# A change to a kernel

A Trainium2 kernel in raw Bass. Each change is traced through the code before it is run; then its result is given, and at the end why.

## The inputs

The reference program's inputs, by name, type and shape:

~~~text
x: float32 [4, 256, 256]
ctx_512: float32 [4, 256, 64]
mask_SxS2_bk1: bool [256, 256]
mask_BxS2_bf0: bool [4, 256]
g_xattn: float32 [2]
g_ffn: float32 [2]
L0_xattn_Wq: float32 [64, 64]
L0_xattn_Wk: float32 [64, 64]
L0_xattn_gamma_raw: float32 []
L0_ffn_gate_up_proj: float32 [4, 256, 512]
L0_ffn_down_proj: float32 [4, 256, 256]
L1_xattn_Wq: float32 [64, 64]
L1_xattn_bq: float32 [64]
L1_xattn_Wk: float32 [64, 64]
L1_xattn_bk: float32 [64]
L1_ffn_gate_w: float32 [256, 64]
L1_ffn_w_gate: float32 [64, 256, 96]
L1_ffn_w_up: float32 [64, 256, 96]
L1_ffn_w_down: float32 [64, 96, 256]
~~~

## The kernel

This version passes the check below. Parts that the changes do not touch are left out, as marked.

~~~python
from contextlib import ExitStack
import concourse.bass as bass
from concourse import mybir
F32 = mybir.dt.float32
U8 = mybir.dt.uint8
BF16 = mybir.dt.bfloat16
F16 = mybir.dt.float16
I32 = mybir.dt.int32
U32 = mybir.dt.uint32
ALU = mybir.AluOpType
ACT = mybir.ActivationFunctionType
P = 128
# ... lines 13 to 15 left out
TOP_K_EXPERTS = 8
MASKED = -1e35
FLOOR = -1e30
REMOVED = -3e38
N_BANKS = 8
BANK = 512
PHASES = 2
CAP = 96
# ... lines 24 to 36 stand in the diff
    C = ctx_in.shape[2]
    NT = B * S // P
    HB = S // P
    NE0, _, GU = gate_up.shape
    I0 = GU // 2
    KC = D // P
    IC = I0 // P
    T = B * S
# ... lines 45 to 48 left out
    ROUNDS = -(-TOPK // 8)
# ... lines 50 to 55 left out
    REGION = -(-(T // PHASES) // CAP) * CAP
    NP = NE // 2
    PAIRS = PHASES * NP
    UNITS = 2 * PAIRS
    HT = NT // PHASES
# ... lines 61 to 70 left out
    Y_MAIN, Y_OVER = NP * 2 * CAP, (-(-(T * TOP_K_EXPERTS) // CAP // 2) * 2 + 2) * CAP
    y_dram = nc.dram_tensor("expert_y", [2 * Y_MAIN + Y_OVER, D], F32, kind="Internal").ap()
    def y_row(p):
        return Y_OVER + pair_of_experts(p) * 2 * CAP + (0 if p < NP else Y_MAIN)
    with ExitStack() as stack:
        def sb(name, shape, dt=F32):
            return stack.enter_context(nc.sbuf_tensor(name, shape, dt))
        def sem(name):
            return stack.enter_context(nc.semaphore(name))
        ident = sb("ident", [P, P])
        xs = sb("xs", [P, NT, D])
# ... lines 82 to 88 left out
        sim = sb("sim", [P, NT, S])
        work = sb("work", [P, NT, S])
        top8 = sb("top8", [P, NT, ROUNDS, 8])
        adj = sb("adj", [P, NT, S])
        scores = sb("scores", [P, NT, S])
        x3 = scores
        mask_s8 = sb("mask_s8", [P, HB, S], U8)
        mask_b8 = sb("mask_b8", [P, B, S], U8)
        pen_s = sb("pen_s", [P, HB, S])
        pen_b = sb("pen_b", [P, B, S])
        pen = sb("pen", [P, NT, S])
# ... lines 100 to 113 left out
        xn = sb("xn", [P, NT, D])
# ... lines 115 to 128 left out
        logits = sb("logits", [P, NT, NE])
        logits_left = sb("logits_left", [P, NT, NE])
# ... lines 131 to 138 left out
        before = sb("before", [P, P], BF16)
# ... lines 140 to 144 left out
        place8 = sb("place8", [P, NT, TOP_K_EXPERTS])
        place_at = sb("place_at", [P, NT, TOP_K_EXPERTS], U32)
        x_rows = sb("x_rows", [P, NT, D])
        empty_rows = sb("empty_rows", [P, 2 * D])
        pick_w = sb("pick_w", [P, NT, TOP_K_EXPERTS])
        n_over = sb("n_over", [P, NR])
        n_over_i = sb("n_over_i", [P, 2, NR], I32)
# ... lines 152 to 154 left out
        region_id = sb("region_id", [P, NR])
        over_y_row = sb("over_y_row", [P, NR])
        pick_over = sb("pick_over", [P, NT, TOP_K_EXPERTS])
        pick_pair = sb("pick_pair", [P, NT, TOP_K_EXPERTS])
# ... lines 159 to 164 stand in the diff
        over_list = sb("over_list", [1, 3, P], I32)
        over_total = sb("over_total", [1, 4], I32)
        def flat(home):
            return home[:].rearrange("p t s -> p (t s)")
        WG, WD = 2 * KC * 2 * I1, 2 * D
        wgu_own = sb("wgu", [P, 1, 7 * WG])
        wd_own = sb("wd", [P, 1, 3 * WD])
        homes = [flat(t) for t in (base, adj, sim, xn, pen, y0_t, xs)]
        wgu_at = [flat(wgu_own)[:, n * WG:(n + 1) * WG] for n in range(7)]
        for home in homes:
            wgu_at += [home[:, n * WG:(n + 1) * WG] for n in range(2)]
        proj_flat, pen_b_flat, wd_flat, ctx_flat = flat(proj_rows), flat(pen_b), flat(wd_own), flat(ctx_rows)
        in_home = [home[0:I1, 2 * WG:2 * WG + WD] for home in homes]
        wd_at = [proj_flat[0:I1, n * WD:(n + 1) * WD] for n in range(8)] + [wd_flat[0:I1, n * WD:(n + 1) * WD] for n in range(3)]
        wd_at += [ctx_flat[0:I1, 0:WD], in_home[0], in_home[1], in_home[2]]
        wd_at += [in_home[3], in_home[4], pen_b_flat[0:I1, 0:WD], in_home[5], pen_b_flat[0:I1, WD:2 * WD], in_home[6]]
        wgu = [w.rearrange("p (h k n) -> p h k n", h=2, k=KC) for w in wgu_at]
        wd = [w.rearrange("p (h d) -> p h d", h=2) for w in wd_at]
# ... lines 183 to 194 stand in the diff
            return over_home[:, cut[-2]:cut[-1]]
        over_x_row = over_buffer(D)[0:CAP]
        over_x_t = over_buffer(KC * CAP).rearrange("p (k c) -> p k c", k=KC)
        over_wgu = over_buffer(KC * 2 * I1).rearrange("p (k n) -> p k n", k=KC)
        over_wd = over_buffer(D)[0:I1]
        over_silu, over_h = over_buffer(CAP)[0:I1], over_buffer(CAP)[0:I1]
        over_y = over_buffer(D)[0:CAP]
        picked_part = over_buffer(TOP_K_EXPERTS * NE).rearrange("p (k n) -> p k n", k=TOP_K_EXPERTS)
        psum = stack.enter_context(nc.psum_tensor("psum", [P, N_BANKS, BANK], F32))
        ld = {n: sem("ld_" + n) for n in ("x", "ctx", "w", "bias", "gates", "ms", "mb", "gu", "down", "router")}
        ident_zero, ident_ready = sem("ident_zero"), sem("ident_ready")
        bank_filled = sem("bank_filled")
        evac = {who: sem(who + "_evac") for who in ("act", "dve")}
        tanh_ready = sem("tanh_ready")
        coef_ready = sem("coef_ready")
        dve_step = sem("dve_step")
        pen_step, pen_ready = sem("pen_step"), sem("pen_ready")
        sig_ready, adj_ready = sem("sig_ready"), sem("adj_ready")
        base_ready = sem("base_ready")
        var_ready, rstd_ready, shift_ready = sem("var_ready"), sem("rstd_ready"), sem("shift_ready")
        top8_ready, rest_ready = sem("top8_ready"), sem("rest_ready")
        ab_ready = sem("ab_ready")
        xn_ready = sem("xn_ready")
        h0_ready = sem("h0_ready")
        ebias_ready, exp_ready, dead_ready = sem("ebias_ready"), sem("exp_ready"), sem("dead_ready")
        l_neg_ready, e_ready, rw_ready = sem("l_neg_ready"), sem("e_ready"), sem("rw_ready")
        consts_ready, rows_ready, rows_cleared = sem("consts_ready"), sem("rows_ready"), sem("rows_cleared")
        x3_ready, x_rows_ready = sem("x3_ready"), sem("x_rows_ready")
        chosen_ready, place_ready = sem("chosen_ready"), sem("place_ready")
        placed_a = [sem(f"placed_a{g}") for g in range(TOP_K_EXPERTS // 2)]
        placed_b = [sem(f"placed_b{b}") for b in range(B // 2)]
        x_landed = [sem(f"x_landed{n}") for n in range(X_RING)]
        w_landed = [sem(f"w_landed{n}") for n in range(W_RING)]
        y_landed = [sem(f"y_landed{n}") for n in range(Y_RING)]
        xt_filled, xt_copied, gu_filled = sem("xt_filled"), sem("xt_copied"), sem("gu_filled")
        silu1_ready, h_ready, y_filled, y_ready = sem("silu1_ready"), sem("h_ready"), sem("y_filled"), sem("y_ready")
        over_diag_ready, over_list_filled, over_ready = sem("over_diag_ready"), sem("over_list_filled"), sem("over_ready")
        over_x, over_w, over_landed = sem("over_x"), sem("over_w"), sem("over_landed")
        over_xt_filled, over_xt_copied, over_gu_filled = sem("over_xt_filled"), sem("over_xt_copied"), sem("over_gu_filled")
        over_silu_ready, over_h_ready = sem("over_silu_ready"), sem("over_h_ready")
# ... lines 235 to 240 stand in the diff
            fills.append((name, engine))
            return len(fills) - 1
        F_CTX, F_PROJ, F_SIM, F_SCORE = {}, {}, {}, {}
        F_CTX[0] = add_fill("ctx", "act")
        F_W = add_fill("w", "dve")
        F_PROJ[0, 0], F_PROJ[1, 0] = add_fill("q0", "act"), add_fill("k0", "dve")
        F_SIM[0], F_SIM[1] = add_fill("sim", "dve"), add_fill("sim", "act")
        F_CTX[1] = add_fill("ctx", "act")
        F_PROJ[0, 1], F_PROJ[1, 1] = add_fill("q0", "act"), add_fill("k0", "act")
        F_SIM[2], F_SIM[3] = add_fill("sim", "act"), add_fill("sim", "act")
# ... lines 251 to 313 left out
        def need(eng, semaphore, n):
            if not (isinstance(n, int) and n <= 0):
                eng.wait_ge(semaphore, n)
        def load_over(eng):
            eng.wait_ge(over_ready, 1)
            return eng.value_load(over_total[0:1, 0:1], min_val=1, max_val=MAX_OVER)
        def load_over_entry(eng, n, j, most):
            return eng.value_load(over_list[0:1, n, bass.ds(j, 1)], min_val=0, max_val=most)
        OVER_XT, OVER_Y, OVER_GU = 6, 6, 7
        def pick_of(n):
# ... lines 324 to 329 stand in the diff
            sp.dma_start(ctx_rows[:], ctx_f).then_inc(ld["ctx"], 16)
            for i, w in enumerate((wq0, wk0, wq1, wk1)):
                sp.dma_start(w_rows[:, i, :], w).then_inc(ld["w"], 16)
            sp.dma_start(bias1[:, 0:1], bq1.rearrange("(c a) -> c a", a=1)).then_inc(ld["bias"], 16)
            sp.dma_start(bias1[:, 1:2], bk1.rearrange("(c a) -> c a", a=1)).then_inc(ld["bias"], 16)
            sp.dma_start(xs[:], x_f).then_inc(ld["x"], 16)
# ... lines 336 to 339 left out
            sp.dma_start(mask_b8[:].rearrange("p b s -> p (b s)"), mask_bs.rearrange("(a b) s -> a (b s)", a=1).to_broadcast([P, B * S])).then_inc(ld["mb"], 16)
# ... lines 341 to 346 left out
            by_pair = rows_dram[0:NR * REGION].rearrange("(e r) d -> e (r d)", e=PAIRS)
            sp.dma_start(by_pair[:, 0:2 * CAP * D].rearrange("e (p n) -> p e n", p=CAP),
                         empty_rows[0:CAP].rearrange("p (a n) -> p a n", a=1).to_broadcast([CAP, PAIRS, 2 * D])).then_inc(rows_cleared, 16)
            def clear_y(first, last):
                part = y_dram[first:last].rearrange("(e p h) d -> p e (h d)", p=CAP, h=2)
                sp.dma_start(part, empty_rows[0:CAP].rearrange("p (a n) -> p a n", a=1).to_broadcast(list(part.shape))).then_inc(y_cleared, 16)
            def load_weights(p):
# ... lines 354 to 360 stand in the diff
            def load_first_rows(p):
                n = p % X_RING
                if p < TOP_K_EXPERTS // 2:
                    sp.wait_ge(placed_a[p], 16 * 2 * HT)
# ... lines 365 to 368 left out
            def load_over_weights(pair, half):
                sp.dma_start(over_wgu.rearrange("p k n -> p (k n)"),
                             w_gate_up[bass.ds(pair, 1), :, bass.ds(half, 1)].rearrange("a p h n -> p (a h n)")).then_inc(over_w, 16)
                sp.dma_start(over_wd, w_down[bass.ds(pair, 1), :, bass.ds(half, 1)].rearrange("a p h d -> p (a h d)")).then_inc(over_w, 16)
            def load_over_rows(first):
                sp.dma_start(over_x_row, rows_dram[bass.ds(first, 2 * CAP)].rearrange("(p h) d -> p h d", h=2)[:, 0]).then_inc(over_x, 16)
            def run_over():
                total_over = load_over(sp)
                with sp.Fori(0, total_over) as j:
                    first_next = load_over_entry(sp, 0, j + 1, NR * REGION)
                    pair_next = load_over_entry(sp, 1, j + 1, NP - 1)
                    half_next = load_over_entry(sp, 2, j + 1, 1)
                    sp.wait_ge(over_xt_filled, j + 1)
                    load_over_rows(first_next)
                    sp.wait_ge(over_y_filled, j + 1)
                    load_over_weights(pair_next, half_next)
                    sp.wait_ge(over_y_ready, j + 2)
                    sp.dma_start(y_dram[bass.ds(j * CAP, CAP)], over_y).then_inc(over_landed, 16)
                return total_over
            emptied(sp, F_SCORE[B - 1])
# ... lines 389 to 395 stand in the diff
            sp.wait_ge(bank_filled, F_XNT[B - 1] + 1)
            for p in range(13, 15):
                load_weights(p)
            sp.wait_ge(bank_filled, F_UP[2 * NE0 - 1] + 1)
            for p in range(X_FIRST):
                load_first_rows(p)
            sp.wait_ge(bank_filled, F_YT[B - 1] + 1)
            sp.wait_ge(ebias_ready, NT)
            for p in range(15, 19):
                load_weights(p)
            sp.wait_ge(x3_ready, NT)
# ... lines 407 to 422 stand in the diff
                sp.dma_start(out_f[:, t], x3[:, t]).then_inc(stored, 16)
            sp.wait_ge(stored, 16 * NT)
            sp.wait_ge(over_x, total_over * 16 + 16)
            sp.wait_ge(over_w, total_over * 32 + 32)
            sp.sem_inc(over_begun, 1)
        @block.gpsimd
        def _(pool):
            pool.memset(ident[:], 0.0).then_inc(ident_zero, 1)
            pool.wait_ge(ident_zero, 1)
            pool.affine_select(out=ident[:], in_=ident[:], compare_op=ALU.not_equal, fill=1.0, base=0,
# ... lines 433 to 449 left out
            pool.tensor_scalar(pen_s[:], mask_s8[:], MASKED, None, ALU.mult).then_inc(pen_step, 1)
# ... lines 451 to 453 left out
            for b in range(B):
                for h in range(HB):
                    pool.tensor_tensor(pen[:, b * HB + h], pen_s[:, h], pen_b[:, b], ALU.add).then_inc(pen_ready, 1)
            def inverse_deviation(n, b):
                tiles, count = span(b), layernorm_count(n, b)
                pool.wait_ge(var_ready, count)
                pool.tensor_tensor(rstd[:, n, tiles], var_eps[:, n, tiles], minus_half[:, tiles], ALU.pow).then_inc(rstd_ready, 1)
                pool.wait_ge(rstd_ready, count)
                pool.tensor_tensor(shift[:, n, tiles], neg_mean[:, n, tiles], rstd[:, n, tiles], ALU.mult).then_inc(shift_ready, 1)
# ... lines 463 to 473 left out
            pool.tensor_scalar(a_scale[:], rstd[:, 0], coef[:, 2:3], 1.0, ALU.mult, ALU.add).then_inc(ab_ready, 1)
# ... lines 475 to 485 left out
            def scatter(t, k, placed):
                pool.indirect_dma_start(rows_dram, bass.IndirectOffsetOnAxis(ap=place_at[:, t, k:k + 1], axis=0),
                                        x_rows[:, t, :], None).then_inc(placed, 16)
            def place_first_half(placed_from, placed_to):
                for n in range(placed_from, placed_to):
                    g, t, k = n // (2 * HT), n // 2 % HT, 2 * (n // (2 * HT)) + n % 2
                    if n < 2 * HT and n % (2 * HB) == 0:
                        pool.wait_ge(rows_cleared, 16)
                        pool.wait_ge(place_ready, n // (2 * HB) + 1)
                        pool.wait_ge(x_rows_ready, HB * (n // (2 * HB) + 1))
# ... lines 496 to 505 left out
            for b in (2, 3):
                pool.wait_ge(place_ready, b + 1)
                pool.wait_ge(x_rows_ready, HB * (b + 1))
# ... lines 509 to 511 left out
            def gather(n):
                t, k = pick_of(n)
                if n >= G_RING:
                    pool.wait_ge(summed, n - G_RING + 1)
                pool.indirect_dma_start(gathered[:, n % G_RING], None, y_dram[0:Y_MAIN + Y_OVER] if t < HT else y_dram,
                                        bass.IndirectOffsetOnAxis(ap=gather_at[:, t, k:k + 1], axis=0)).then_inc(gather_landed[n % G_RING], 16)
            def y_stored(last):
                for p in range(last - Y_RING + 1, last + 1):
                    pool.wait_ge(y_landed[p % Y_RING], 16 * (p // Y_RING + 1))
            y_stored(NP - 1)
            total_over = load_over(pool)
            pool.wait_ge(over_landed, total_over * 16 + 1)
            pool.sem_inc(over_begun, 1)
            pool.wait_ge(dead_ready, B)
# ... lines 526 to 535 stand in the diff
                if i >= N_BANKS:
                    emptied(pe, i - N_BANKS)
            pe.wait_ge(ident_ready, 1)
            def transpose_ctx(half):
                begin(F_CTX[half])
                for t in range(NT // 2):
                    last = pe.transpose(bank(F_CTX[half])[0:C, t * P:(t + 1) * P], ctx_rows[:, half * (NT // 2) + t, :], ident[:])
# ... lines 543 to 580 left out
            def transpose_adj(b):
                i = F_ADJT[b]
                begin(i)
                pe.wait_ge(adj_ready, HB * (b + 1))
# ... lines 585 to 589 left out
            def transpose_normed(fill, rows, ready, b):
                i = fill[b]
                begin(i)
                pe.wait_ge(ready, HB * (b + 1))
# ... lines 594 to 669 left out
            def rank_rows(b):
                i = F_RANK[b]
                begin(i)
                pe.wait_ge(chosen_ready, b + 1)
                for h in range(HB):
                    t = b * HB + h
                    at = bank(i)[:, h * NE:(h + 1) * NE]
# ... lines 677 to 693 left out
            for t in range(NT):
                phase, n = t // (NT // PHASES), t % (NT // PHASES)
# ... lines 696 to 709 left out
            def gate_up1(u):
# ... lines 711 to 714 left out
                need(pe, h_ready, u - 1)
                for part in range(2):
                    for k in range(KC):
                        last = pe.matmul(psum[0:I1, 2 + h, part * CAP:(part + 1) * CAP], wgu[w_slot(p)][:, h, k, part * I1:(part + 1) * I1],
                                         x_slots_t[:, h, k, :], start=k == 0, stop=k == KC - 1)
                last.then_inc(gu_filled, 1)
            def down1(u):
                p, h = u // 2, u % 2
                pe.wait_ge(h_ready, u + 1)
                need(pe, y_ready, u - 1)
                pe.matmul(psum[0:CAP, 4 + h, 0:D], h1_t[:, h], wd[w_slot(p)][:, h], start=True, stop=True).then_inc(y_filled, 1)
            def list_over():
# ... lines 727 to 732 stand in the diff
                    pe.wait_ge(over_x, j * 16 + 16)
                    pe.wait_ge(over_y_ready, j + 1)
                    pe.sem_inc(over_begun, 1)
                    for k in range(KC):
                        last = pe.transpose(psum[:, OVER_XT, k * CAP:(k + 1) * CAP], over_x_row[:, k * P:(k + 1) * P], ident[0:CAP, 0:CAP])
                    last.then_inc(over_xt_filled, 1)
                    pe.wait_ge(over_xt_copied, j + 1)
                    pe.wait_ge(over_w, j * 32 + 32)
                    pe.sem_inc(over_begun, 1)
                    for part in range(2):
                        for k in range(KC):
                            last = pe.matmul(psum[0:I1, OVER_GU, part * CAP:(part + 1) * CAP], over_wgu[:, k, part * I1:(part + 1) * I1],
                                             over_x_t[:, k, :], start=k == 0, stop=k == KC - 1)
                    last.then_inc(over_gu_filled, 1)
                    pe.wait_ge(over_h_ready, j + 1)
                    pe.sem_inc(over_begun, 1)
                    pe.matmul(psum[0:CAP, OVER_Y, KC * CAP:KC * CAP + D], over_h, over_wd, start=True, stop=True).then_inc(over_y_filled, 1)
            transpose_slots(0)
            transpose_slots(1)
# ... lines 752 to 757 stand in the diff
                if u:
                    down1(u - 1)
                if u + 2 < UNITS:
                    transpose_slots(u + 2)
            down1(UNITS - 1)
        @block.scalar
        def _(act):
# ... lines 765 to 791 left out
            for b in range(B):
                emptied(act, F_SIM[b])
                act.activation(adj[:, span(b)], sim[:, span(b)], ACT.Sigmoid).then_inc(sig_ready, 1)
# ... lines 795 to 801 left out
            for t in range(NT):
                act.activation(base[:, t], xs[:, t], ACT.Identity, bias=a_shift[:, t:t + 1], scale=a_scale[:, t:t + 1]).then_inc(base_ready, 1)
            def normalise(n, b):
                act.wait_ge(shift_ready, layernorm_count(n, b))
                for t in tiles_of(b):
                    dst, ready = (x_rows[:, t], x_rows_ready) if n == 3 else (xn[:, t], xn_ready)
                    act.activation(dst, xs[:, t], ACT.Identity, bias=shift[:, n, t:t + 1], scale=rstd[:, n, t:t + 1]).then_inc(ready, 1)
# ... lines 809 to 832 left out
            def copy_logits(b):
                filled(F_LOGIT[b])
                act.copy(logits[:, span(b)].rearrange("p h n -> p (h n)"), bank(F_LOGIT[b])[:, 0:HB * NE]).then_inc(evac["act"], 1)
            def exp_logits(b):
                act.wait_ge(l_neg_ready, b + 1)
                for t in tiles_of(b):
                    act.activation(e_val[:, t], logits[:, t], ACT.Exp, bias=l_neg[:, t:t + 1]).then_inc(e_ready, 1)
            def finish_x3(b):
                act.wait_ge(dead_ready, b + 1)
                for t in tiles_of(b):
                    act.activation(x3[:, t], xs[:, t], ACT.Identity, bias=dead_nan[:, t:t + 1]).then_inc(x3_ready, 1)
# ... lines 844 to 885 left out
            evacuate_xnt(F_XNT2, False, 3)
            exp_logits(2)
            copy_logits(3)
            exp_logits(3)
# ... lines 890 to 895 stand in the diff
                act.activation(silu1[:, u % 2], psum[0:I1, 2 + u % 2, 0:CAP], ACT.Silu).then_inc(silu1_ready, 1)
            def copy_y(u):
                p, h = u // 2, u % 2
                act.wait_ge(y_filled, u + 1)
                if h == 0 and p >= Y_RING:
                    act.wait_ge(y_landed[p % Y_RING], 16 * (p // Y_RING))
                act.copy(y_slots[p % Y_RING][:, h], psum[0:CAP, 4 + h, 0:D]).then_inc(y_ready, 1)
            def run_over():
                total_over = load_over(act)
                act.sem_inc(over_y_ready, 1)
                with act.Fori(0, total_over) as j:
                    act.wait_ge(over_gu_filled, j + 1)
                    act.activation(over_silu, psum[0:I1, OVER_GU, 0:CAP], ACT.Silu).then_inc(over_silu_ready, 1)
                    act.wait_ge(over_y_filled, j + 1)
                    act.wait_ge(over_landed, j * 16 + 1)
                    act.copy(over_y, psum[0:CAP, OVER_Y, KC * CAP:KC * CAP + D]).then_inc(over_y_ready, 1)
            def store_y(p):
                n = p % Y_RING
                act.wait_ge(y_ready, 2 * p + 2)
                if p == NP:
                    act.wait_ge(y_cleared, 32)
                act.dma_start(y_dram[y_row(p):y_row(p) + 2 * CAP].rearrange("(p h) d -> p (h d)", h=2),
                              y_slots[n].rearrange("p h d -> p (h d)")).then_inc(y_landed[n], 16)
            def load_rows(p):
                n = p % X_RING
                if p == X_FIRST:
                    for placed in placed_a:
                        act.wait_ge(placed, 16 * 2 * HT)
                if p == NP:
                    for placed in placed_b:
                        act.wait_ge(placed, 16 * HB * TOP_K_EXPERTS)
# ... lines 927 to 943 left out
        def _(dve):
            steps = [0]
            def link(ins):
                steps[0] += 1
                ins.then_inc(dve_step, 1)
                dve.wait_ge(dve_step, steps[0])
            def filled(i):
                dve.wait_ge(bank_filled, i + 1)
            def statistics(n, b):
                tiles, both = tiles_of(b), span(b)
# ... lines 954 to 960 left out
                dve.tensor_scalar(var_eps[:, n, both], mv[:, n, both, 1], EPS, None, ALU.add).then_inc(var_ready, 1)
# ... lines 962 to 968 left out
            def keep_top(b):
                emptied(dve, F_SIM[b])
                tiles = range(b * HB, (b + 1) * HB)
                for r in range(ROUNDS):
                    for t in tiles:
                        if r:
                            dve.wait_ge(rest_ready, t % HB + 1 + HB * ((ROUNDS - 1) * b + r - 1))
                        dve.max(top8[:, t, r], (work if r else sim)[:, t]).then_inc(top8_ready, 1)
                    if r < ROUNDS - 1:
                        for t in tiles:
                            dve.wait_ge(top8_ready, t % HB + 1 + HB * (ROUNDS * b + r))
# ... lines 980 to 1008 left out
            def masked_scores(b):
                tiles = tiles_of(b)
                dve.wait_ge(rstd_ready, layernorm_count(2, b))
                for t in tiles:
                    last = dve.scalar_tensor_tensor(out=work[:, t], in0=xs[:, t], scalar=mv[:, 2, t, 0:1], in1=scores[:, t],
# ... lines 1014 to 1022 left out
            def add_softmax(b):
                tiles, both = tiles_of(b), span(b)
# ... lines 1025 to 1031 left out
                for t in tiles:
                    last = dve.scalar_tensor_tensor(out=xs[:, t], in0=work[:, t], scalar=inv_sum[:, t:t + 1], in1=xs[:, t],
# ... lines 1034 to 1036 left out
            def choose_experts(b):
                tiles, both = tiles_of(b), span(b)
# ... lines 1039 to 1047 left out
            def place_rows(b):
                tiles, both = tiles_of(b), span(b)
# ... lines 1050 to 1097 left out
            dve.tensor_scalar(n_over[:], bank(F_COUNT)[:, 0:NR], 1.0, -1.0, ALU.max, ALU.add).then_inc(evac["dve"], 1)
            emptied(dve, F_COUNT)
            def list_over(step):
                region, chunk, later, second, pair = (over_of[:, n:n + 1] for n in range(5))
# ... lines 1102 to 1133 left out
                elif step == 9:
                    dve.tensor_scalar(over_diag[:, 0], ident[:], chunk, None, ALU.mult)
                    dve.tensor_scalar(over_diag[:, 1], ident[:], pair, None, ALU.mult)
                    dve.tensor_scalar(over_diag[:, 2], ident[:], second, None, ALU.mult).then_inc(over_diag_ready, 1)
                elif step == 13:
                    dve.wait_ge(over_list_filled, 1)
                    link(dve.tensor_copy(over_list[:].rearrange("p n j -> p (n j)"), psum[0:1, OVER_GU, 0:3 * P]))
                    dve.sem_inc(over_ready, 1)
# ... lines 1142 to 1146 left out
            def router_weights(b, step):
                tiles, both = tiles_of(b), span(b)
                if step == 0:
                    dve.wait_ge(e_ready, tiles.stop)
                    dve.wait_ge(chosen_ready, b + 1)
                    for t in tiles:
                        last = dve.scalar_tensor_tensor(out=e_val[:, t], in0=chosen[:, t], scalar=1.0, in1=e_val[:, t], op0=ALU.mult,
                                                        op1=ALU.mult, accum_out=e_sum[:, t:t + 1])
                    link(last)
                elif step == 1:
                    link(dve.reciprocal(e_scale[:, both], e_sum[:, both]))
                    link(dve.tensor_scalar(e_scale[:, both], e_scale[:, both], tg[:, 3:4], None, ALU.mult))
                else:
                    dve.tensor_tensor(rw[:, both], e_val[:, both], e_scale[:, both].rearrange("p (t a) -> p t a", a=1).to_broadcast([P, HB, NE]),
                                      ALU.mult).then_inc(rw_ready, 1)
            def find_picks(t, step):
                def of_picks(row):
                    return row.rearrange("p (a n) -> p a n", a=1).to_broadcast([P, TOP_K_EXPERTS, NE])
                if step == 0:
                    at = place8[:, t].rearrange("p (k a) -> p k a", a=1).to_broadcast([P, TOP_K_EXPERTS, NE])
                    link(dve.tensor_tensor(picked, of_picks(place[:, t]), at, ALU.is_equal))
                elif step == 1:
                    link(dve.tensor_tensor(picked_part, picked, of_picks(rw[:, t]), ALU.mult))
                elif step == 2:
                    link(dve.tensor_reduce(pick_w[:, t], picked_part, mybir.AxisListType.X, ALU.add))
                elif step == 3:
# ... lines 1173 to 1179 stand in the diff
                elif step == 1:
# ... lines 1181 to 1200 stand in the diff
                need(dve, summed, n - HT + 1)
# ... lines 1202 to 1210 stand in the diff
                dve.wait_ge(xt_filled, u + 1)
                need(dve, gu_filled, u - 1)
                dve.tensor_copy(x_slots_t[:, u % 2].rearrange("p k n -> p (k n)"), psum[:, u % 2, 0:KC * CAP]).then_inc(xt_copied, 1)
            def up_times_silu1(u):
                dve.wait_ge(silu1_ready, u + 1)
                need(dve, y_filled, u - 1)
                dve.tensor_tensor(h1_t[:, u % 2], silu1[:, u % 2], psum[0:I1, 2 + u % 2, CAP:2 * CAP], ALU.mult).then_inc(h_ready, 1)
            def run_over():
                total_over = load_over(dve)
                with dve.Fori(0, total_over) as j:
                    dve.wait_ge(over_xt_filled, j + 1)
                    dve.tensor_copy(over_x_t.rearrange("p k n -> p (k n)"), psum[:, OVER_XT, 0:KC * CAP]).then_inc(over_xt_copied, 1)
                    dve.wait_ge(over_silu_ready, j + 1)
                    dve.tensor_tensor(over_h, over_silu, psum[0:I1, OVER_GU, CAP:2 * CAP], ALU.mult).then_inc(over_h_ready, 1)
            copy_slots_t(0)
            copy_slots_t(1)
            for u in range(UNITS):
                if u == 2 * OVER_AFTER:
                    run_over()
# ... lines 1230 to 1247 stand in the diff
def kernel(**inputs):
    import numpy as _np
    import concourse.bacc as _bacc
    from concourse import mybir as _mybir
# ... lines 1252 to 1275 left out
~~~

## The check

Each version is built for the chip and then run in the instruction-level simulator with its race detector on. The run must end, and the outputs must be finite and agree with the reference within bounds. A version can fail by a data race, a semaphore race, a deadlock, NaN or inf, wrong values, a read of memory that it has not written, or a refusal by the build. The simulator fills memory that was never written with NaN and refuses most reads of bytes that still belong to an earlier tile. The race detector takes semaphore waits and drains, with what follows from them, as order. Queue order serves between TensorE's matmuls and transposes, except in the row-tile case below; on another engine it does not order a compute instruction's write after an earlier compute instruction's read, whatever the distance. It also counts as data races, when nothing orders them, two engines on one PSUM bank and 32-partition quadrant, reads included; two matmuls from different row tiles of one tiling mode into one bank and quadrant; and two Pool instructions in which different Q7 cores both read or both write the same 16 partitions, the cores being counted from each operand's start partition. A wait on an engine's compute instruction covers its earlier compute instructions. Most reads of SBUF or PSUM bytes last written under another tensor's name are refused, padding included.

## Change 1, to the kernel above

~~~diff
--- before.py
+++ after.py
@@ -24,13 +24,14 @@
 W_RING = 21
 X_RING = 8
 X_FIRST = 12
-Y_RING = 4
+Y_RING = 8
 G_RING = 8
-OVER_AFTER = 36
+OVER_AFTER = 30
 LIST_AT = 13
+LAST_AT = 21
+SUM_FROM = 78
 PAIR_FACTOR = 1821
 PAIR_SHIFT = 14
-SUM_FROM = 88
 def gated_layers_kernel(nc, x, ctx_in, mask_ss, mask_bs, g_xattn, g_ffn, wq0, wk0, gamma_raw, gate_up, down,
                         wq1, bq1, wk1, bk1, router_w, w_gate_up, w_down, out):
     B, S, D = x.shape
@@ -159,6 +160,9 @@
         pick_slot = sb("pick_slot", [P, NT, TOP_K_EXPERTS])
         pick_int = sb("pick_int", [P, NT, TOP_K_EXPERTS], I32)
         gather_at = sb("gather_at", [P, NT, TOP_K_EXPERTS], U32)
+        last_pair = sb("last_pair", [P, TOP_K_EXPERTS])
+        last_pair_of = sb("last_pair_of", [TOP_K_EXPERTS, 1])
+        pairs_needed = sb("pairs_needed", [1, TOP_K_EXPERTS], I32)
         over_of = sb("over_of", [P, 8])
         over_of_i = sb("over_of_i", [P, 2], I32)
         over_diag = sb("over_diag", [P, 3, P])
@@ -183,12 +187,15 @@
         x_home = gu_w[:].rearrange("p e k n -> p (e k n)")
         x_slots = [x_home[0:CAP, n * 2 * D:(n + 1) * 2 * D].rearrange("p (h d) -> p h d", h=2) for n in range(X_RING)]
         y_home = down_w[:].rearrange("p e i d -> p (e i d)")
-        y_slots = [y_home[0:CAP, n * 2 * D:(n + 1) * 2 * D].rearrange("p (h d) -> p h d", h=2) for n in range(Y_RING)]
+        y_at = [y_home[0:CAP, n * 2 * D:(n + 1) * 2 * D] for n in range(4)]
+        y_at += [flat(t)[0:CAP] for t in (logits, logits_left, pen_s)] + [top8[:].rearrange("p t r e -> p (t r e)")[0:CAP, 0:2 * D]]
+        y_slots = [y.rearrange("p (h d) -> p h d", h=2) for y in y_at]
         x_slots_t = flat(silu0)[:, 0:2 * KC * CAP].rearrange("p (n k c) -> p n k c", n=2, k=KC)
         silu1 = flat(up0)[0:I1, 0:2 * CAP].rearrange("p (n c) -> p n c", n=2)
         h1_t = flat(up0)[0:I1, 2 * CAP:4 * CAP].rearrange("p (n c) -> p n c", n=2)
         picked = h0_t[:].rearrange("p n i t -> p (n i t)").rearrange("p (k n) -> p k n", k=TOP_K_EXPERTS)
         gathered = flat(work).rearrange("p (n d) -> p n d", n=G_RING)
+        late_homes = [flat(t).rearrange("p (n d) -> p n d", n=G_RING) for t in (sim, xn, pen, xs)]
         over_home, cut = flat(xn_t), [0]
         def over_buffer(n):
             cut.append(cut[-1] + n)
@@ -235,6 +242,9 @@
         over_y_filled, over_y_ready, over_begun = sem("over_y_filled"), sem("over_y_ready"), sem("over_begun")
         y_cleared, gather_at_ready, summed = sem("y_cleared"), sem("gather_at_ready"), sem("summed")
         gather_landed = [sem(f"gather_landed{n}") for n in range(G_RING)]
+        late_landed = [sem(f"late_landed{n}") for n in range(TOP_K_EXPERTS - 1 + HT)]
+        last_ready, last_turned, last_found, last_row = sem("last_ready"), sem("last_turned"), sem("last_found"), sem("last_row")
+        pairs_ready, y_done = sem("pairs_ready"), sem("y_done")
         stored = sem("stored")
         fills = []
         def add_fill(name, engine):
@@ -324,6 +334,8 @@
             phase, m = n // (HT * TOP_K_EXPERTS), n % (HT * TOP_K_EXPERTS)
             return phase * HT + m % HT, (TOP_K_EXPERTS - 1 - m // HT)
         PICKS = NT * TOP_K_EXPERTS
+        def late_sem(k, t):
+            return late_landed[TOP_K_EXPERTS - 1 - k + (t - HT if k == 0 else 0)]
         block = stack.enter_context(nc.Block())
         @block.sync
         def _(sp):
@@ -354,7 +366,7 @@
                 if NP <= p < NP + W_RING:
                     return
                 n, e = w_slot(p), pair_of_experts(p)
-                if p >= W_RING:
+                if p >= NP:
                     sp.wait_ge(y_filled, 2 * (p - W_RING) + 2)
                 sp.dma_start(wgu[n].rearrange("p h k n -> p (h k n)"), w_gate_up[e].rearrange("p h n -> p (h n)")).then_inc(w_landed[n], 16)
                 sp.dma_start(wd[n].rearrange("p h d -> p (h d)"), w_down[e].rearrange("p h d -> p (h d)")).then_inc(w_landed[n], 16)
@@ -389,7 +401,7 @@
             for p in range(7):
                 load_weights(p)
             clear_y(0, Y_OVER)
-            clear_y(y_row(PAIRS - 3), y_row(PAIRS - 1) + 2 * CAP)
+            clear_y(Y_OVER + Y_MAIN, Y_OVER + 2 * Y_MAIN)
             sp.wait_ge(var_ready, layernorm_count(1, B - 1))
             for p in range(7, 13):
                 load_weights(p)
@@ -407,16 +419,22 @@
             sp.wait_ge(x_rows_ready, NT)
             for p in range(19, W_RING):
                 load_weights(p)
-            for p in range(W_RING, PAIRS):
-                if p == NP:
-                    for placed in placed_b:
-                        sp.wait_ge(placed, 16 * HB * TOP_K_EXPERTS)
-                    load_over_rows(0)
-                    load_over_weights(0, 0)
-                    sp.sem_inc(over_landed, 1)
-                    sp.wait_ge(y_cleared, 32)
-                    total_over = run_over()
+            for p in range(W_RING, NP):
+                sp.wait_ge(y_filled, 2 * (2 * (p - W_RING) + 1))
                 load_weights(p)
+            for placed in placed_b:
+                sp.wait_ge(placed, 16 * HB * TOP_K_EXPERTS)
+            load_over_rows(0)
+            load_over_weights(0, 0)
+            sp.sem_inc(over_landed, 1)
+            sp.wait_ge(y_cleared, 32)
+            total_over = run_over()
+            for q in range(NP, PAIRS):
+                p = NP + W_RING + (q - NP) // 2
+                if (q - NP) % 2 == 0 and p < PAIRS:
+                    load_weights(p)
+                sp.wait_ge(y_landed[q % Y_RING], 16 * (q // Y_RING + 1))
+                sp.sem_inc(y_done, 1)
             for n in [HT * TOP_K_EXPERTS - HT + t for t in range(HT)] + [PICKS - HT + t for t in range(HT)]:
                 t = pick_of(n)[0]
                 sp.wait_ge(summed, n + 1)
@@ -526,10 +544,19 @@
             pool.wait_ge(gather_at_ready, 1)
             for n in range(PICKS // 2):
                 gather(n)
-            for n in range(PICKS // 2, PICKS):
-                if n % (2 * HT) == 0:
-                    y_stored(PAIRS - 4 + (n - PICKS // 2) // (2 * HT))
-                gather(n)
+            def gather_late(k):
+                pairs = pool.value_load(pairs_needed[0:1, k:k + 1], min_val=1, max_val=NP)
+                pool.wait_ge(y_done, pairs)
+                pool.sem_inc(over_begun, 1)
+                for t in range(HT, NT):
+                    n = HT * (TOP_K_EXPERTS - 1 - k) + t - HT
+                    pool.indirect_dma_start(late_homes[n // G_RING][:, n % G_RING], None, y_dram,
+                                            bass.IndirectOffsetOnAxis(ap=gather_at[:, t, k:k + 1], axis=0)).then_inc(late_sem(k, t), 16)
+            pool.wait_ge(pairs_ready, 1)
+            pool.wait_ge(gather_at_ready, 2)
+            pool.wait_ge(y_filled, 2 * (NP + W_RING))
+            for k in reversed(range(TOP_K_EXPERTS)):
+                gather_late(k)
         @block.tensor
         def _(pe):
             def begin(i):
@@ -727,6 +754,13 @@
                 pe.wait_ge(over_diag_ready, 1)
                 pe.matmul(psum[:, OVER_GU, 0:3 * P], ones_f[:], over_diag[:].rearrange("p n j -> p (n j)"),
                           start=True, stop=True).then_inc(over_list_filled, 1)
+            def turn_last_pairs():
+                pe.wait_ge(last_ready, 1)
+                pe.transpose(psum[0:TOP_K_EXPERTS, OVER_GU, 0:P], last_pair[:], ident[:]).then_inc(last_turned, 1)
+            def last_pairs_row():
+                pe.wait_ge(last_found, 1)
+                pe.matmul(psum[0:1, OVER_GU, 0:TOP_K_EXPERTS], last_pair_of[:], ident[0:TOP_K_EXPERTS, 0:TOP_K_EXPERTS],
+                          start=True, stop=True).then_inc(last_row, 1)
             def run_over():
                 total_over = load_over(pe)
                 with pe.Fori(0, total_over) as j:
@@ -752,6 +786,10 @@
             for u in range(UNITS):
                 if u == LIST_AT:
                     list_over()
+                if u == LAST_AT:
+                    turn_last_pairs()
+                if u == LAST_AT + 3:
+                    last_pairs_row()
                 if u == 2 * OVER_AFTER:
                     run_over()
                 gate_up1(u)
@@ -890,6 +928,9 @@
             finish_x3(3)
             act.preload_act_table(ACT.Silu)
             act.wait_ge(h0_ready, 2 * NE0)
+            act.wait_ge(chosen_ready, B)
+            act.wait_ge(adj_ready, NT)
+            act.wait_ge(pen_ready, NT)
             def silu_gate(u):
                 act.wait_ge(gu_filled, u + 1)
                 need(act, h_ready, u - 1)
@@ -1173,7 +1214,7 @@
                     link(dve.tensor_tensor(picked_part, picked, of_picks(over_y_row[:, NE:NR] if t < HT else over_y_row[:, 0:NE]), ALU.mult))
                 else:
                     link(dve.tensor_reduce(pick_over[:, t], picked_part, mybir.AxisListType.X, ALU.add))
-            def find_y_rows(step):
+            def find_pairs(step):
                 if step == 0:
                     link(dve.tensor_scalar(pick_int[:], place_at[:].bitcast(I32), 7, None, ALU.arith_shift_right))
                     link(dve.tensor_scalar(pick_int[:], pick_int[:], PAIR_FACTOR, None, ALU.mult))
@@ -1181,20 +1222,30 @@
                     link(dve.tensor_scalar(pick_int[:], pick_int[:], PAIR_SHIFT, None, ALU.arith_shift_right))
                     link(dve.tensor_copy(pick_pair[:], pick_int[:]))
                 elif step == 2:
-                    link(dve.scalar_tensor_tensor(out=pick_slot[:], in0=pick_pair[:], scalar=-2.0 * REGION, in1=place8[:], op0=ALU.mult, op1=ALU.add))
-                    link(dve.tensor_scalar(pick_int[:], pick_slot[:], -1.0, None, ALU.add))
+                    dve.tensor_reduce(last_pair[:], pick_pair[:, HT:NT].rearrange("p t k -> p k t"), mybir.AxisListType.X, ALU.max).then_inc(last_ready, 1)
+                elif step == 5:
+                    dve.wait_ge(last_turned, 1)
+                    dve.tensor_reduce(last_pair_of[:], psum[0:TOP_K_EXPERTS, OVER_GU, 0:P], mybir.AxisListType.X, ALU.max).then_inc(last_found, 1)
+                elif step == 9:
+                    dve.wait_ge(last_row, 1)
+                    dve.tensor_scalar(pairs_needed[:], psum[0:1, OVER_GU, 0:TOP_K_EXPERTS], 1.0, None, ALU.add).then_inc(pairs_ready, 1)
+            def find_y_rows(phase, step):
+                tiles = slice(phase * HT, (phase + 1) * HT)
+                at, slot, pair, over, number = place8[:, tiles], pick_slot[:, tiles], pick_pair[:, tiles], pick_over[:, tiles], pick_int[:, tiles]
+                if step == 0:
+                    link(dve.scalar_tensor_tensor(out=slot, in0=pair, scalar=-2.0 * REGION, in1=at, op0=ALU.mult, op1=ALU.add))
+                    link(dve.tensor_scalar(number, slot, -1.0, None, ALU.add))
+                elif step == 1:
+                    link(dve.tensor_scalar(number, number, 1, None, ALU.arith_shift_right))
+                    link(dve.tensor_tensor(over, over, number, ALU.add))
+                elif step == 2:
+                    link(dve.scalar_tensor_tensor(out=pair, in0=pair, scalar=-2.0 * (REGION - CAP), in1=at, op0=ALU.mult, op1=ALU.add))
+                    link(dve.tensor_scalar(pair, pair, -1.0 + Y_OVER + (Y_MAIN if phase else -Y_MAIN), None, ALU.add))
                 elif step == 3:
-                    link(dve.tensor_scalar(pick_int[:], pick_int[:], 1, None, ALU.arith_shift_right))
-                    link(dve.tensor_tensor(pick_over[:], pick_over[:], pick_int[:], ALU.add))
-                elif step == 4:
-                    link(dve.scalar_tensor_tensor(out=pick_pair[:], in0=pick_pair[:], scalar=-2.0 * (REGION - CAP), in1=place8[:], op0=ALU.mult, op1=ALU.add))
-                    dve.tensor_scalar(pick_pair[:, 0:HT], pick_pair[:, 0:HT], -1.0 - Y_MAIN + Y_OVER, None, ALU.add)
-                    link(dve.tensor_scalar(pick_pair[:, HT:NT], pick_pair[:, HT:NT], -1.0 + Y_MAIN + Y_OVER, None, ALU.add))
-                elif step == 5:
-                    link(dve.tensor_tensor(pick_over[:], pick_over[:], pick_pair[:], ALU.subtract))
-                elif step == 6:
-                    link(dve.scalar_tensor_tensor(out=pick_over[:], in0=pick_slot[:], scalar=2.0 * CAP, in1=pick_over[:], op0=ALU.is_gt, op1=ALU.mult))
-                    dve.tensor_tensor(gather_at[:], pick_pair[:], pick_over[:], ALU.add).then_inc(gather_at_ready, 1)
+                    link(dve.tensor_tensor(over, over, pair, ALU.subtract))
+                    link(dve.scalar_tensor_tensor(out=over, in0=slot, scalar=2.0 * CAP, in1=over, op0=ALU.is_gt, op1=ALU.mult))
+                else:
+                    dve.tensor_tensor(gather_at[:, tiles], pair, over, ALU.add).then_inc(gather_at_ready, 1)
             def add_pick(n):
                 t, k = pick_of(n)
                 dve.wait_ge(gather_landed[n % G_RING], 16 * (n // G_RING + 1))
@@ -1202,9 +1253,16 @@
                 dve.scalar_tensor_tensor(out=x3[:, t], in0=gathered[:, n % G_RING], scalar=pick_w[:, t, k:k + 1], in1=x3[:, t],
                                          op0=ALU.mult, op1=ALU.add).then_inc(summed, 1)
             LIST_FROM = 1
-            WEIGHTS_FROM = LIST_FROM + 14
-            FIND_FROM = WEIGHTS_FROM + 3 * B
-            ROWS_FROM = FIND_FROM + 5 * NT
+            PAIRS_FROM = LIST_FROM + 14
+            FIND_FROM = PAIRS_FROM + 3 * B
+            FIND_STEPS = 5 * HT + 5
+            def add_late_pick(n):
+                t, k = pick_of(n)
+                m = n - PICKS // 2
+                dve.wait_ge(late_sem(k, t), 16 if k == 0 else 16 * HT)
+                need(dve, summed, n - HT + 1)
+                dve.scalar_tensor_tensor(out=x3[:, t], in0=late_homes[m // G_RING][:, m % G_RING], scalar=pick_w[:, t, k:k + 1], in1=x3[:, t],
+                                         op0=ALU.mult, op1=ALU.add).then_inc(summed, 1)
             dve.wait_ge(h0_ready, 2 * NE0)
             dve.wait_ge(x3_ready, NT)
             def copy_slots_t(u):
@@ -1230,18 +1288,21 @@
                 up_times_silu1(u)
                 if u + 2 < UNITS:
                     copy_slots_t(u + 2)
-                if LIST_FROM <= u < WEIGHTS_FROM:
+                if LIST_FROM <= u < PAIRS_FROM:
                     list_over(u - LIST_FROM)
-                elif WEIGHTS_FROM <= u < FIND_FROM:
-                    router_weights((u - WEIGHTS_FROM) // 3, (u - WEIGHTS_FROM) % 3)
-                elif FIND_FROM <= u < ROWS_FROM:
-                    find_picks((u - FIND_FROM) // 5, (u - FIND_FROM) % 5)
-                elif ROWS_FROM <= u < ROWS_FROM + 7:
-                    find_y_rows(u - ROWS_FROM)
+                elif PAIRS_FROM <= u < FIND_FROM:
+                    find_pairs(u - PAIRS_FROM)
+                    router_weights((u - PAIRS_FROM) // 3, (u - PAIRS_FROM) % 3)
+                elif FIND_FROM <= u < FIND_FROM + PHASES * FIND_STEPS:
+                    phase, step = (u - FIND_FROM) // FIND_STEPS, (u - FIND_FROM) % FIND_STEPS
+                    if step < 5 * HT:
+                        find_picks(phase * HT + step // 5, step % 5)
+                    else:
+                        find_y_rows(phase, step - 5 * HT)
                 if SUM_FROM <= u < SUM_FROM + PICKS // 2:
                     add_pick(u - SUM_FROM)
             for n in range(PICKS // 2, PICKS):
-                add_pick(n)
+                add_late_pick(n)
 _INS = ["x", "ctx_512", "mask_SxS2_bk1", "mask_BxS2_bf0", "g_xattn", "g_ffn", "L0_xattn_Wq", "L0_xattn_Wk",
         "L0_xattn_gamma_raw", "L0_ffn_gate_up_proj", "L0_ffn_down_proj", "L1_xattn_Wq", "L1_xattn_bq", "L1_xattn_Wk",
         "L1_xattn_bk", "L1_ffn_gate_w"]
~~~

### Trace

**Step 1. The diff in order.**
- Constants: `Y_RING` 4→8, `OVER_AFTER` 36→30, new `LAST_AT` 21, `SUM_FROM` 88→78.
- New SBUF: `last_pair` [P,8], `last_pair_of` [8,1], `pairs_needed` [1,8] I32.
- Y slots 4..7 lie in `logits`, `logits_left`, `pen_s`, `top8`; `late_homes` in `sim`, `xn`, `pen`, `xs`.
- 11 `late_landed` semaphores and six others.
- SP: weight waits changed, phase-2 rows of `y_dram` all cleared, `run_over` moved out, `y_done` loop.
- Pool: `gather_late` with a register wait.
- PE: a transpose and a matmul in bank 7.
- ACT: three waits before its unit loop.
- DVE: `find_pairs`, `find_y_rows` per phase, `add_late_pick`.

**Step 2. Sizes.** Batches 0..3 are used. The printed numbers fit S = D = 256, B = 4, HB = 2, NT = 8, HT = 4. REGION = 576, and the division by 9 (1821/2^14) of a row shifted by 7 gives pairs of 1152 rows. NR ≤ 128 fits NE = 64, NP = 32, PAIRS = 64, UNITS = 128. PICKS = 64.

**Step 3. Y slots.** A slot needs [96, 512]. `logits` and `logits_left` are 8*64 = 512 and `pen_s` is 2*256 = 512. `top8` is 64*ROUNDS, so it needs ROUNDS ≥ 8; TOPK is in a left-out line.
Can ACT overwrite a live value at pair 4? Pool reads `pen_s` for `pen`, closed by `act.wait_ge(pen_ready, NT)`. `top8` feeds the masks ahead of `adj`, and `adj_ready` NT is waited for. `logits` and `logits_left` serve the expert choice, and `chosen_ready` B is waited for; the printed later DVE steps use `e_val`, `chosen` and `rw`. The bodies of the choice are not shown. The three waits stand before the unit loop and need no unit, so they block nobody for ever.

**Step 4. Y ring counts.** Slot p%8: pair 8 waits for 16, pair 63 for 16*7. `y_stored(31)` waits on p = 24..31 for 64, four stores each. SP waits for q = 32 on slot 0 at 80 and q = 63 on slot 7 at 128. A slot's next store is issued only after ACT has seen the last one land, so no other increment can meet a wait.

**Step 5. Weights in phase 1.** p = 21 waits for `y_filled` 2, p = 22 for 6, p = 31 for 42. The slot's former user, p-21, needs 2, 4 and 22, so each new wait is at least as strong. Pair 31 is used at u = 62, long after 42 fills; no cycle.

**Step 6. Weights in phase 2.** q = 32 loads p = 53 after `y_filled` 66; q = 34 loads 54 after 68; q = 52 loads 63 after 86. Before p = 63, SP has waited for pair 51 to be stored, which needs only weights ≤ 52. The loaded p stays above q, so the loop makes progress.

**Step 7. Do late gathers overwrite live weights?** `sim` holds wgu slots 11, 12 and wd 14; `xn` 13, 14 and wd 15; `pen` 15, 16 and wd 16; `xs` 19, 20 and wd 20. Pool waits for `y_filled` 106, so PE has finished pairs 0..52. Pairs 53..63 use the slots of 32..42, by the wait on p-21. If these are 0..10, they lie in own space, `base` and `adj`, with wd in `proj_rows` and `wd`, and nothing overlaps. If `w_slot` were p%21 throughout, pair 53 would sit in slot 11, inside `sim`. `w_slot` is left out. The set of homes leaves out exactly `base` and `adj`, which fits 0..10, but no printed line settles it; this remains the chief risk.

**Step 8. `pairs_needed`.** Phase-1 tiles have `+Y_MAIN`, so their `pick_pair` is 0..31, and phase 0 has 32..63. The maximum plus one lies in 1..32, within `max_val=NP`. Is pair i the i-th done in phase 2? The former k=7 and k=6 gathers waited only for pair 60, which is right only if the top pairs come last in order; `y_row` uses the same number. SP raises `y_done` in q order, once each, after the store lands. The wait on a register therefore covers the rows read. Overflow picks read rows covered by `over_landed`.

**Step 9. New PSUM chain.** DVE u = 17 writes `last_pair` from linked `pick_pair`. PE at u = 21 transposes it into psum[0:8, 7, 0:128]. DVE u = 20 waits for that after `copy_slots_t(22)`; PE needs no later DVE step to reach its u = 21. PE at u = 24 waits for `last_found`, multiplies [8,1] with [8,8] into [1,8]; DVE u = 24 waits for `last_row`. Bank 7 was last read by DVE at u = 14, before `last_ready`. At `run_over` the matmul into bank 7 waits for `over_xt_copied`, which comes after DVE's step-9 read. Values stay ≤ 32 and are exact. TensorE writes PSUM and DVE reads one PSUM tensor, as the Trainium skill's PSUM page permits.

**Step 10. DVE schedule.** List 1..14, pairs 15..26, find 27..76, sums 78..109. Phase 0: tiles 0..3 at 27..46, y rows 47..51; phase 1: 52..71 and 72..76. `gather_at_ready` becomes 1, then 2. The arithmetic equals the former steps, sliced, and each dependent pair is linked. `find_pairs` has already filled `pick_pair` for all tiles, and the maximum is taken before phase 1 rewrites it.

**Step 11. `run_over` at u = 60.** This is before phase 2. SP has issued weights to p = 31 and waits for `placed_b`, which Pool raises without any unit. Stores to the over rows wait for `y_cleared` 32. Over buffers and `picked_part` are separate cuts. ACT's call is not shown but would use the same constant. DVE at u = 78 needs pair 31 stored, unit 63: slack exists.

**Step 12. Late sums.** k = 7: m = 0..3, semaphore 0, four DMAs, wait 64. k = 1: semaphore 6. k = 0: semaphores 7..10, wait 16 each. The full count of a shared semaphore means all four landed. Home index m/8, m%8 agrees on both sides; m = 31 is home 3, slot 7. `summed` n-3 orders x3.

**Step 13. Clears.** Rows Y_OVER+Y_MAIN up to Y_OVER+2*Y_MAIN, 6144 rows, 32 blocks of 192. ACT waits for 32 at p = NP before storing there, so clears and stores are ordered and no gathered row is unwritten. Phase-0 rows are untouched.

**Step 14. Forecast.** No fault is found in the printed lines. The riskiest new access is the late gather into weight homes; `pool.wait_ge(y_filled, 2 * (NP + W_RING))` closes it, given the slot map of step 7. If it fails, a data race there is the likeliest. The version is expected to pass.

Verdict before the run: it passes the check (chance of passing: 77 in 100).

### Result

The version passed the check. It also gave the right result on a Trainium2 chip.

## Why change 1 passed

A near version deadlocked:

~~~text
DeadlockException: Deadlock detected!
simulate(): machine quiescent with 7 timeline(s) still parked — deadlock:
  Core 0: DVE waits for PL, PL waits for DVE.
  The program has branches, so an instruction said to be still to come may never run.
  Core 0: DVE is stuck at I-5668 (TensorScalarPtr, kernel.py:1251): gather_landed0 (Sem211) is 0 and must be >= 16. PL I-752 (DMACopy, kernel.py:534) would add 16, but comes 1 instruction after I-751, where PL is stuck; 3 more instructions would add to it.
[cut]
~~~

From that version to this one (the hunks that bear on the fault; 2 others are left out):

~~~diff
--- before.py
+++ after.py
@@ -1229,20 +1230,21 @@
                     dve.wait_ge(last_row, 1)
                     dve.tensor_scalar(pairs_needed[:], psum[0:1, OVER_GU, 0:TOP_K_EXPERTS], 1.0, None, ALU.add).then_inc(pairs_ready, 1)
-            def find_y_rows(step):
-                if step == 2:
-                    link(dve.scalar_tensor_tensor(out=pick_slot[:], in0=pick_pair[:], scalar=-2.0 * REGION, in1=place8[:], op0=ALU.mult, op1=ALU.add))
-                    link(dve.tensor_scalar(pick_int[:], pick_slot[:], -1.0, None, ALU.add))
+            def find_y_rows(phase, step):
+                tiles = slice(phase * HT, (phase + 1) * HT)
+                at, slot, pair, over, number = place8[:, tiles], pick_slot[:, tiles], pick_pair[:, tiles], pick_over[:, tiles], pick_int[:, tiles]
+                if step == 0:
+                    link(dve.scalar_tensor_tensor(out=slot, in0=pair, scalar=-2.0 * REGION, in1=at, op0=ALU.mult, op1=ALU.add))
+                    link(dve.tensor_scalar(number, slot, -1.0, None, ALU.add))
+                elif step == 1:
+                    link(dve.tensor_scalar(number, number, 1, None, ALU.arith_shift_right))
+                    link(dve.tensor_tensor(over, over, number, ALU.add))
+                elif step == 2:
+                    link(dve.scalar_tensor_tensor(out=pair, in0=pair, scalar=-2.0 * (REGION - CAP), in1=at, op0=ALU.mult, op1=ALU.add))
+                    link(dve.tensor_scalar(pair, pair, -1.0 + Y_OVER + (Y_MAIN if phase else -Y_MAIN), None, ALU.add))
                 elif step == 3:
-                    link(dve.tensor_scalar(pick_int[:], pick_int[:], 1, None, ALU.arith_shift_right))
-                    link(dve.tensor_tensor(pick_over[:], pick_over[:], pick_int[:], ALU.add))
-                elif step == 4:
-                    link(dve.scalar_tensor_tensor(out=pick_pair[:], in0=pick_pair[:], scalar=-2.0 * (REGION - CAP), in1=place8[:], op0=ALU.mult, op1=ALU.add))
-                    dve.tensor_scalar(pick_pair[:, 0:HT], pick_pair[:, 0:HT], -1.0 - Y_MAIN + Y_OVER, None, ALU.add)
-                    link(dve.tensor_scalar(pick_pair[:, HT:NT], pick_pair[:, HT:NT], -1.0 + Y_MAIN + Y_OVER, None, ALU.add))
-                elif step == 5:
-                    link(dve.tensor_tensor(pick_over[:], pick_over[:], pick_pair[:], ALU.subtract))
-                elif step == 6:
-                    link(dve.scalar_tensor_tensor(out=pick_over[:], in0=pick_slot[:], scalar=2.0 * CAP, in1=pick_over[:], op0=ALU.is_gt, op1=ALU.mult))
-                    dve.tensor_tensor(gather_at[:], pick_pair[:], pick_over[:], ALU.add).then_inc(gather_at_ready, 1)
+                    link(dve.tensor_tensor(over, over, pair, ALU.subtract))
+                    link(dve.scalar_tensor_tensor(out=over, in0=slot, scalar=2.0 * CAP, in1=over, op0=ALU.is_gt, op1=ALU.mult))
+                else:
+                    dve.tensor_tensor(gather_at[:, tiles], pair, over, ALU.add).then_inc(gather_at_ready, 1)
             def add_pick(n):
                 t, k = pick_of(n)
@@ -1253,7 +1255,6 @@
             LIST_FROM = 1
             PAIRS_FROM = LIST_FROM + 14
-            WEIGHTS_FROM = PAIRS_FROM + 10
-            FIND_FROM = WEIGHTS_FROM + 3 * B
-            ROWS_FROM = FIND_FROM + 5 * NT
+            FIND_FROM = PAIRS_FROM + 3 * B
+            FIND_STEPS = 5 * HT + 5
             def add_late_pick(n):
                 t, k = pick_of(n)
@@ -1290,12 +1291,13 @@
                 if LIST_FROM <= u < PAIRS_FROM:
                     list_over(u - LIST_FROM)
-                elif PAIRS_FROM <= u < WEIGHTS_FROM:
+                elif PAIRS_FROM <= u < FIND_FROM:
                     find_pairs(u - PAIRS_FROM)
-                elif WEIGHTS_FROM <= u < FIND_FROM:
-                    router_weights((u - WEIGHTS_FROM) // 3, (u - WEIGHTS_FROM) % 3)
-                elif FIND_FROM <= u < ROWS_FROM:
-                    find_picks((u - FIND_FROM) // 5, (u - FIND_FROM) % 5)
-                elif ROWS_FROM <= u < ROWS_FROM + 5:
-                    find_y_rows(2 + u - ROWS_FROM)
+                    router_weights((u - PAIRS_FROM) // 3, (u - PAIRS_FROM) % 3)
+                elif FIND_FROM <= u < FIND_FROM + PHASES * FIND_STEPS:
+                    phase, step = (u - FIND_FROM) // FIND_STEPS, (u - FIND_FROM) % FIND_STEPS
+                    if step < 5 * HT:
+                        find_picks(phase * HT + step // 5, step % 5)
+                    else:
+                        find_y_rows(phase, step - 5 * HT)
                 if SUM_FROM <= u < SUM_FROM + PICKS // 2:
                     add_pick(u - SUM_FROM)
~~~

The tight place is DVE's program order between publishing the gather rows and consuming the first gathered pick. The rule comes from the code. `add_pick(0)` runs at `SUM_FROM` = 78 and waits on `gather_landed[0]`. Pool issues that gather only after `pool.wait_ge(gather_at_ready, 1)`, which a later DVE instruction can never satisfy.

Here `FIND_FROM` = 15 + 12 = 27 and `FIND_STEPS` = 25. Phase 0's final `find_y_rows` step therefore raises `gather_at_ready` at u = 51 and phase 1's at u = 76, both before 78. The per-phase split, and running `router_weights` in the same units as `find_pairs`, provide this.

In the near version `WEIGHTS_FROM` = 25, `FIND_FROM` = 37 and `ROWS_FROM` = 77. Its step 6, holding the only `gather_at_ready` increment, falls at u = 81. DVE stops at u = 78 first. The message shows this: DVE stuck with `gather_landed0` at 0, and PL I-752 one instruction behind I-751. The message does not name the semaphore I-751 waits on; it is likely `gather_at_ready`. In the earlier kernel, step 6 stood at u = 73 and `SUM_FROM` at 88.

The trace in hindsight. The forecast was right. Step 10 holds the deciding numbers, recounted correctly: y rows at 47..51 and 72..76, sums from 78. It never states the cycle with Pool that they exclude, and step 14 ranks the late gather as the chief risk instead.

Step 7 is false in "leaves out exactly `base` and `adj`": `late_homes` takes `sim`, `xn`, `pen` and `xs`, so `y0_t` is left out too, three of seven homes. That weakens its inference about slots 0..10.

Step 7 rested on the left-out `w_slot`, step 3 on the unprinted `TOPK` and expert-choice bodies, step 8 on the unprinted `pair_of_experts`, and step 11 on ACT's unseen call. The pass settles these doubts for the checker on the tested inputs.

To carry over. When a software-pipelined consumer is moved earlier in one engine's unit loop, compute the unit of the last increment that its partner engine needs and confirm that it precedes the unit of the consumer's wait on that partner.
